# A change to a kernel

A Trainium2 kernel in raw Bass. Each change is traced through the code before it is run; then its result is given, and at the end why.

## The inputs

From the reference program:

~~~python
kernel_name = 'mk_macaron_d1_jaxref_r8_1f7a91'
~~~

The reference program's inputs, by name, type and shape:

~~~text
L0_attn_x: float32 [1, 2048, 128]
L0_attn_in_proj_w: float32 [128, 288]
L0_attn_conv_w: float32 [4, 1, 288]
L0_attn_conv_b: float32 [288]
L0_attn_theta: float32 [1, 1, 32, 4, 4]
L0_attn_decay_slopes: float32 [28]
L0_attn_anchor_slopes: float32 [4]
L0_attn_score_scale: float32 [32]
L0_attn_deriv_logits: float32 [3]
L0_attn_norm_scale: float32 [32]
L0_attn_W_re: float32 [16, 4]
L0_attn_W_im: float32 [16, 4]
L0_attn_out_proj_w: float32 [128, 128]
L0_ffn_gate_w: float32 [8, 128]
L0_ffn_gate_b: float32 [8]
L0_ffn_w1: float32 [8, 512, 128]
L0_ffn_b1: float32 [8, 512]
L0_ffn_w2: float32 [8, 128, 512]
L0_ffn_b2: float32 [8, 128]
~~~

## The kernel

This version passes the check below. Parts that the changes do not touch are left out, as marked.

~~~python
from contextlib import ExitStack
import numpy as np
import concourse.bass as bass
from concourse import mybir
F32 = mybir.dt.float32
BF16 = mybir.dt.bfloat16
I32 = mybir.dt.int32
ALU = mybir.AluOpType
ACT = mybir.ActivationFunctionType
AX = mybir.AxisListType
P = 128
L = 2048
D = 128
NT = L // P
GT = 4
NG = NT // GT
CH = GT * P
E = 8
HID = 512
HC = HID // P
NBLK = NT + E - 1
RING = 4
LEAD = 3
TURNS = (NBLK - LEAD - RING) // RING
K = 32
H = D // K
M = 4
A = 4
CK = 4
PAD = CK - 1
TOTAL = 2 * D + K
EPS = 1e-5
ROUND = 12582912.0
# ... lines 34 to 36 left out
S_DIV = 1.0 / (2.0 * H * M)
class Steps:
    def __init__(self, engine, semaphore):
        self.engine, self.semaphore, self.count = engine, semaphore, 0
    def did(self, instruction):
        self.count += 1
        instruction.then_inc(self.semaphore, 1)
    def wait(self):
        self.engine.wait_ge(self.semaphore, self.count)
    def then(self, instruction):
        self.did(instruction)
        self.wait()
def build(nc, x, gate_w, gate_b, w1, b1, w2, b2, in_w, conv_w, conv_b, theta, score_par, deriv,
          norm_scale, w_reim, out_w, out):
    with ExitStack() as ctx:
        def sb(name, shape, dt=F32):
            return ctx.enter_context(nc.sbuf_tensor(name, shape, dt))
        def pb(name, shape=(P, 512), dt=F32):
            return ctx.enter_context(nc.psum_tensor(name, list(shape), dt))
        def sem(name):
            return ctx.enter_context(nc.semaphore(name))
        sorted_rows = nc.dram_tensor("sorted_rows", (NBLK * P, D), F32, kind="Internal").ap()
        slot_rows = nc.dram_tensor("slot_rows", (NBLK * P, D), F32, kind="Internal").ap()
        sorted_v = sorted_rows.rearrange("(b p) d -> p b d", p=P)
# ... lines 61 to 69 left out
        cbv_sb = sb("cbv_sb", [P, 2])
        th_sb = sb("th_sb", [P, M])
        sp_sb = sb("sp_sb", [P, CK + 3])
        dl_sb = sb("dl_sb", [P, 3])
        dmix = sb("dmix", [P, 8])
        ns_sb = sb("ns_sb", [P, 2, M])
        wri_sb = sb("wri_sb", [P, 2, M, H])
        wbd_sb = sb("wbd_sb", [P, 2 * M, K, H])
        ow_sb = sb("ow_sb", [P, D])
        ident = sb("ident", [P, P])
        head_mask = sb("head_mask", [P, K])
        before = sb("before", [P, P], BF16)
        ones_b = sb("ones_b", [P, P], BF16)
        first_tile = sb("first_tile", [P, E, NT])
        rev_e = sb("rev_e", [P, E])
        ones_e = sb("ones_e", [P, E])
# ... lines 86 to 91 stand in the diff
        anchor = sb("anchor", [P, 4])
        head_i = sb("head_i", [P, 1], I32)
        xr = sb("xr", [P, NT, D])
        xn = sb("xn", [P, NT, D])
        yg = sb("yg", [P, NT, D])
        rows = sb("rows", [P, RING, D])
        res = sb("res", [P, NBLK, D])
        st = sb("st", [P, NT, 6])
        ln = sb("ln", [P, 8, NT])
# ... lines 101 to 106 left out
        cmp_b = sb("cmp_b", [1, NBLK, E])
        exp_f = sb("exp_f", [1, NBLK])
        exp_i = sb("exp_i", [1, NBLK], I32)
        xT = sb("xT", [P, PAD + L])
        xsT = sb("xsT", [P, 2, P])
        hb = sb("hb", [P, 2, HID])
        hT = sb("hT", [P, 2, HID])
        zs = sb("zs", [P, PAD + CH])
# ... lines 115 to 132 stand in the diff
        p_a = pb("p_a")
        p_b = pb("p_b")
        p_c = pb("p_c")
        p_d = pb("p_d")
        p_y = pb("p_y")
# ... lines 138 to 143 stand in the diff
        SQS = p_m[:, 3 * P:4 * P]
        s_x = [sem(f"s_x{g}") for g in range(NG)]
        s_small = sem("s_small")
# ... lines 147 to 149 left out
        s_zero = sem("s_zero")
# ... lines 151 to 158 left out
        th_ready = sem("th_ready")
        pre_dve = sem("pre_dve")
        pre_act = sem("pre_act")
        xn_ready = sem("xn_ready")
        xt_done = sem("xt_done")
        xT_ready = sem("xT_ready")
# ... lines 165 to 170 left out
        xsT_ready = sem("xsT_ready")
        h_done = sem("h_done")
        hb_ready = sem("hb_ready")
        th_done = sem("th_done")
        hT_ready = sem("hT_ready")
        y_done = sem("y_done")
# ... lines 177 to 182 stand in the diff
        pw_ready = sem("pw_ready")
        zv_done = sem("zv_done")
        zg_done = sem("zg_done")
        pwp_done = sem("pwp_done")
# ... lines 187 to 193 stand in the diff
        cos_ready = sem("cos_ready")
        g_ready = sem("g_ready")
        im_ready = sem("im_ready")
        re_ready = sem("re_ready")
        re_sums = sem("re_sums")
        im_sums = sem("im_sums")
        dmx_ready = sem("dmx_ready")
        sq_ready = sem("sq_ready")
        w_done = sem("w_done")
        sq_done = sem("sq_done")
        rs_ready = sem("rs_ready")
        rsp_done = sem("rsp_done")
        yt_ready = sem("yt_ready")
        o_done = sem("o_done")
# ... lines 208 to 213 left out
        def _(sp):
            x_v = x.rearrange("(n p) d -> p n d", p=P)
            out_v = out.rearrange("(n p) d -> p n d", p=P)
            for g in range(NG):
                sp.dma_start(xr[:, GT * g:GT * (g + 1), :], x_v[:, GT * g:GT * (g + 1), :]).then_inc(s_x[g], 16)
            for dst, src in ((gw_sb[:, :], gate_w), (gb_sb[:, :], gate_b.broadcast_to([P, E])),
                             (inw_sb[:, :], in_w),
                             (cw_sb[:, :, :].rearrange("p a b -> p (a b)"), conv_w.broadcast_to([P, CK * 2 * D])),
                             (cbv_sb[:, 0:1], conv_b[:, 0:D].rearrange("a p -> p a")),
                             (cbv_sb[:, 1:2], conv_b[:, D:2 * D].rearrange("a p -> p a")),
                             (th_sb[:, :], theta), (sp_sb[:, :], score_par),
                             (dl_sb[:, :], deriv.broadcast_to([P, 3])),
                             (ns_sb[:, :, :], norm_scale), (wri_sb[:, :, :, :], w_reim),
# ... lines 227 to 233 stand in the diff
            sp.dma_start(b2_sb[:, :, :].rearrange("p e d -> p (e d)"), b2.broadcast_to([P, E * D])).then_inc(s_b, 16)
            def blocks(f):
                b0 = NBLK * f
                def load(b, r):
                    sp.dma_start(rows[:, r % RING, :], sorted_v[:, bass.ds(b, 1), :].rearrange("p a d -> p (a d)")).then_inc(s_rows[r % RING], 16)
                def store(b):
                    sp.wait_ge(yb_ready, b + b0 + 1)
                    sp.dma_start(slot_v[:, bass.ds(b, 1), :], res[:, bass.ds(b, 1), :]).then_inc(s_store, 16)
                def turn(b, r):
                    sp.wait_ge(tx_done, b + b0 - RING + 1)
                    load(b, r)
                    if r > RING:
                        store(b - RING - 1)
                sp.wait_ge(s_scat, 16 * NT * (f + 1))
# ... lines 248 to 254 left out
                for b in range(NBLK - RING - 1, NBLK):
# ... lines 256 to 258 left out
            for g in range(NG):
                sp.wait_ge(x_ready, 2 * NG + g + 1)
                sp.dma_start(out_v[:, GT * g:GT * (g + 1), :], xr[:, GT * g:GT * (g + 1), :]).then_inc(s_out, 16)
            sp.wait_ge(s_out, 16 * NG)
        @block.gpsimd
        def _(pool):
            steps = Steps(pool, pool_step)
            g_ = nc.gpsimd
# ... lines 267 to 272 stand in the diff
            steps.did(g_.memset(first_tile[:, :, :], 1.0))
            steps.did(g_.memset(ones_e[:, :], 1.0))
            steps.did(g_.memset(carry[:, :, :], 0.0))
            steps.did(g_.memset(xT[:, 0:PAD], 0.0))
            steps.did(g_.iota(rev_e[:, :], pattern=[[-1, E]], base=E, channel_multiplier=0, allow_small_or_imprecise_dtypes=True))
            steps.did(g_.iota(blk_no[:, :], pattern=[[1, NBLK]], base=0, channel_multiplier=0, allow_small_or_imprecise_dtypes=True))
            steps.did(g_.iota(head_i[:, :], pattern=[[0, 1]], base=0, channel_multiplier=1))
            steps.did(g_.memset(expand[:, :], 1.0))
            steps.wait()
            steps.did(g_.affine_select(out=ident[:, :], in_=ident[:, :], compare_op=ALU.not_equal, fill=1.0, base=0,
                                       pattern=[[-1, P]], channel_multiplier=1))
            steps.did(g_.affine_select(out=before[:, :], in_=before[:, :], compare_op=ALU.is_ge, fill=0.0, base=-1,
# ... lines 285 to 288 left out
            g_.affine_select(out=head_mask[:, :], in_=head_mask[:, :], compare_op=ALU.is_ge, fill=0.0, base=H - 1,
                             pattern=[[H, K]], channel_multiplier=-1).then_inc(const_ready, 1)
# ... lines 291 to 300 left out
            g_.tensor_scalar(th_sb[:, :], th_sb[:, :], float(1 / (2 * np.pi)), 0.0, ALU.mult, ALU.add).then_inc(th_ready, 1)
# ... lines 302 to 308 left out
            def scatter(f):
                pool.wait_ge(slot_ready, f + 1)
                if f == 0:
                    pool.wait_ge(s_zero, 16)
                for n in range(NT):
                    g_.indirect_dma_start(out=sorted_rows[:, :], out_offset=bass.IndirectOffsetOnAxis(ap=slot_i[:, n:n + 1], axis=0),
                                          in_=xn[:, n, :], in_offset=None).then_inc(s_scat, 16)
            def gather(f):
                pool.wait_ge(s_store, 16 * NBLK * (f + 1))
                if f:
                    pool.wait_ge(x_ready, NG)
                for n in range(NT):
# ... lines 321 to 349 stand in the diff
        def _(act):
            steps = Steps(act, act_step)
            def to_free(q):
                g = q % NG
                act.wait_ge(xt_done, q + 1)
                nc.scalar.copy(xT[:, PAD + CH * g:PAD + CH * (g + 1)], p_t[:, :]).then_inc(xT_ready, 1)
            for g in range(NG):
                to_free(g)
            act.wait_ge(pre_dve, 1)
            nc.scalar.activation(ln1[:, 1:2], ln1[:, 0:1], ACT.Exp, scale=-1.0).then_inc(pre_act, 1)
            act.wait_ge(pre_dve, 2)
            nc.scalar.activation(dl_sb[:, :], dl_sb[:, :], ACT.Exp).then_inc(pre_act, 1)
            act.wait_ge(pre_dve, 3)
            nc.scalar.activation(tw[:, :], pos[:, :], ACT.Exp, scale=ln1[:, 0:1]).then_inc(pre_act, 1)
            def blocks(f):
# ... lines 365 to 376 stand in the diff
                copy_x(1, 1)
                for b in range(LEAD):
                    copy_x(b + 2, b + 2)
# ... lines 380 to 384 left out
                for b in range(NBLK - RING, NBLK):
                    if b + 2 < NBLK:
                        copy_x(b + 2, b + 2)
                    relu(b, b)
# ... lines 389 to 403 stand in the diff
                    act.wait_ge(im_ready, c)
# ... lines 405 to 411 stand in the diff
                    act.wait_ge(sq_done, c)
                act.wait_ge(re_sums, M * (c + 1))
                nc.scalar.activation(sq[:, 0:M, :], num[:, 0:M, :], ACT.Square).then_inc(sq_ready, 1)
                act.wait_ge(dmx_ready, c + 1)
                nc.scalar.activation(sq[:, 2 * M, :], dmx, ACT.Square, scale=float(np.sqrt(EPS / S_DIV / H))).then_inc(sq_ready, 1)
                act.wait_ge(im_sums, M * (c + 1))
                nc.scalar.activation(sq[:, M:2 * M, :], num[:, M:2 * M, :], ACT.Square).then_inc(sq_ready, 1)
            blocks(0)
# ... lines 420 to 456 stand in the diff
                g = q % NG
                pe.wait_ge(xT_ready, q + 1)
                if q >= 2 * NG:
                    pe.wait_ge(slot_ready, 1)
                for n in range(GT * g, GT * (g + 1)):
                    last = mm(LOG[:, n, :], xT[:, PAD + P * n:PAD + P * (n + 1)], gw_sb[:, :], start=True, stop=True)
                last.then_inc(lg_done, 1)
            def ranks(f):
                pe.wait_ge(oh_ready, f + 1)
                oh_v = oh[:, :, :].rearrange("p e n -> p (e n)")
                mm(p_m[:, P:2 * P], before[:, :], oh_v, start=True, stop=True)
                mm(p_m[:, 2 * P:3 * P], ones_b[:, :], oh_v, start=True, stop=True).then_inc(rank_done, 1)
            def blocks(f):
                b0 = NBLK * f
# ... lines 471 to 491 stand in the diff
                def expert_out(b, r, e):
                    pe.wait_ge(hT_ready, b + b0 + 1)
                    if r + b0 >= 2:
                        pe.wait_ge(yb_ready, b + b0 - 1)
                    for j in range(HC):
                        last = mm(p_ys[r % 2][:, 0:P], hT[:, r % 2, P * j:P * (j + 1)],
                                  w2_sb[:, bass.ds(e, 1), j, :].rearrange("p a d -> p (a d)"),
                                  start=(j == 0), stop=(j == HC - 1))
                    last.then_inc(y_done, 1)
# ... lines 501 to 523 left out
                for b in range(NBLK - RING, NBLK):
                    if b + 1 < NBLK:
                        e_h = expert(b + 1)
                    if b + 2 < NBLK:
                        turn_x(b + 2, b + 2)
                    if b + 1 < NBLK:
                        hidden(b + 1, b + 1, e_h)
                    e_y = expert(b - 1)
# ... lines 532 to 539 stand in the diff
            def project_values(c):
                if c >= 1:
                    pe.wait_ge(val_ready, c)
                for j in range(CK):
                    last = mm(p_a[:, :], cw_sb[:, j, 0:D], xT[:, CH * c + j:CH * c + j + CH], start=(j == 0), stop=(j == CK - 1))
                last.then_inc(zv_done, 1)
            def project_gates(c):
                if c >= 1:
                    pe.wait_ge(gate_ready, c)
                for j in range(CK):
                    last = mm(p_b[:, :], cw_sb[:, j, D:2 * D], xT[:, CH * c + j:CH * c + j + CH], start=(j == 0), stop=(j == CK - 1))
                last.then_inc(zg_done, 1)
# ... lines 552 to 595 stand in the diff
                turn(q)
                logits(q)
            ranks(0)
            blocks(0)
            turn(NG)
            turn(NG + 1)
# ... lines 602 to 633 stand in the diff
        def _(dve):
            steps = Steps(dve, dve_step)
            v = nc.vector
            ts, tt, stt = v.tensor_scalar, v.tensor_tensor, v.scalar_tensor_tensor
            def over(ap, n):
                return ap.rearrange("p (a m) -> p a m", a=1).broadcast_to([ap.shape[0], n, ap.shape[1]])
            def each(ap, n):
                return ap.rearrange("p (m a) -> p m a", a=1).broadcast_to([ap.shape[0], ap.shape[1], n])
            def rsqrt(y, a, t):
                steps.then(ts(y.bitcast(I32), a.bitcast(I32), -0.5, RSQRT_SEED, ALU.mult, ALU.add))
                for _ in range(3):
                    steps.then(stt(t, y, -0.5, y, ALU.mult, ALU.mult))
                    steps.then(tt(t, t, a, ALU.mult))
                    steps.then(stt(y, t, 1.5, y, ALU.add, ALU.mult))
            def half_sum(g, f):
# ... lines 649 to 679 stand in the diff
                steps.then(tt(by_token, LOG, over(gb_sb[:, :], NT), ALU.add))
                steps.then(v.tensor_reduce(mx[:, :], by_token, AX.X, ALU.max))
                steps.then(tt(rt[:, 0, :, :], lg[:, :, :], over(mx[:, :], E), ALU.is_equal))
                steps.then(tt(rt[:, 0, :, :], rt[:, 0, :, :], each(rev_e[:, :], NT), ALU.mult))
                steps.then(v.tensor_reduce(mx[:, :], rt[:, 0, :, :].rearrange("p e n -> p n e"), AX.X, ALU.max))
                tt(oh[:, :, :], rt[:, 0, :, :], over(mx[:, :], E), ALU.is_equal).then_inc(oh_ready, 1)
                dve.wait_ge(rank_done, f + 1)
                steps.then(v.tensor_tensor_scan(rt[:, 1, :, :].rearrange("p e n -> p (e n)"),
                                                first_tile[:, :, :].rearrange("p e n -> p (e n)"),
                                                p_m[:, 2 * P:3 * P], 0.0, ALU.mult, ALU.add))
                steps.did(tt(rt[:, 0, :, :], rt[:, 1, :, :], TOT, ALU.subtract))
                steps.then(ts(re8[:, 0, :], rt[:, 1, :, NT - 1], 1.0 / P, 0.5 - 1.0 / (2 * P), ALU.mult, ALU.add))
                steps.did(tt(rt[:, 0, :, :], rt[:, 0, :, :], RANK, ALU.add))
                steps.then(ts(re8[:, 0, :], re8[:, 0, :], ROUND_POS, ROUND_POS, ALU.add, ALU.subtract))
                steps.then(v.tensor_tensor_scan(re8[:, 1, :], ones_e[:, :], re8[:, 0, :], 0.0, ALU.mult, ALU.add))
                steps.did(tt(cmp_b[:, :, :], each(blk_no[:, :], E), over(re8[0:1, 1, :], NBLK), ALU.is_ge))
                steps.then(tt(re8[:, 2, :], re8[:, 1, :], re8[:, 0, :], ALU.subtract))
                steps.then(stt(rt[:, 0, :, :], each(re8[:, 2, :], NT), float(P), rt[:, 0, :, :], ALU.mult, ALU.add))
                steps.then(tt(rt[:, 0, :, :], rt[:, 0, :, :], oh[:, :, :], ALU.mult))
                steps.then(v.tensor_reduce(mx[:, :], rt[:, 0, :, :].rearrange("p e n -> p n e"), AX.X, ALU.add))
                v.tensor_copy(slot_i[:, :], mx[:, :]).then_inc(slot_ready, 1)
                steps.then(v.tensor_reduce(exp_f[:, :], cmp_b[:, :, :], AX.X, ALU.add))
                ts(exp_i[:, :], exp_f[:, :], float(E - 1), None, ALU.min).then_inc(ids_ready, 1)
                dve.wait_ge(ids_ready, f + 1)
            def blocks(f):
                b0 = NBLK * f
# ... lines 706 to 712 stand in the diff
                def add_b2(b, r):
                    e = dve.value_load(exp_i[0:1, bass.ds(b, 1)], min_val=0, max_val=E - 1)
                    dve.wait_ge(y_done, b + b0 + 1)
                    tt(res[:, bass.ds(b, 1), :].rearrange("p a d -> p (a d)"), p_ys[r % 2][:, 0:P],
                       b2_sb[:, bass.ds(e, 1), :].rearrange("p a d -> p (a d)"), ALU.add).then_inc(yb_ready, 1)
                if f == 0:
                    dve.wait_ge(s_b, 32)
                else:
                    dve.wait_ge(s_store, 16 * NBLK)
# ... lines 722 to 735 left out
            def prelude():
# ... lines 737 to 739 left out
                ts(ln1[:, 0:1].bitcast(I32), slope.bitcast(I32), 0x7FFFFFFF, None, ALU.bitwise_and).then_inc(pre_dve, 1)
                steps.then(v.tensor_reduce(dmix[:, 0:1], dl_sb[:, :], AX.X, ALU.max))
                ts(dl_sb[:, :], dl_sb[:, :], dmix[:, 0:1], None, ALU.subtract).then_inc(pre_dve, 1)
# ... lines 743 to 748 left out
                steps.then(ts(ln1[:, 2:3], ln1[:, 1:2], 2.0, None, ALU.add))
                steps.then(v.reciprocal(ln1[:, 2:3], ln1[:, 2:3]))
                steps.then(tt(ln1[:, 1:2], ln1[:, 1:2], ln1[:, 2:3], ALU.mult))
                steps.then(tt(ln1[:, 2:3], ln1[:, 1:2], ln1[:, 1:2], ALU.mult))
                steps.then(ts(ln1[:, 3:4], ln1[:, 2:3], 1.0 / 15, None, ALU.mult))
                for n in range(13, 1, -2):
                    steps.then(stt(ln1[:, 3:4], ln1[:, 3:4], 1.0 / n, ln1[:, 2:3], ALU.add, ALU.mult))
                steps.then(stt(ln1[:, 3:4], ln1[:, 3:4], 1.0, ln1[:, 1:2], ALU.add, ALU.mult))
                steps.then(ts(ln1[:, 4:5], slope, 0.0, None, ALU.max))
                stt(ln1[:, 0:1], ln1[:, 3:4], -2.0, ln1[:, 4:5], ALU.mult, ALU.subtract).then_inc(pre_dve, 1)
                dve.wait_ge(pre_act, 2)
# ... lines 760 to 830 stand in the diff
            blocks(0)
            for g in range(NG):
# ... lines 833 to 855 stand in the diff
                half_sum(g, 1)
def kernel(**inputs):
    import concourse.bacc as _bacc
    from concourse.bass_utils import run_bass_kernel_spmd as _run
    a = {k.removeprefix("L0_"): np.asarray(v) for k, v in inputs.items()}
    wri = np.stack([a["attn_W_re"].reshape(H, M, H), a["attn_W_im"].reshape(H, M, H)], axis=1)
    slopes = np.concatenate([a["attn_decay_slopes"], a["attn_anchor_slopes"]])
    ns = a["attn_norm_scale"].reshape(2, H, M).transpose(1, 0, 2)
    heads = np.concatenate([a["attn_conv_w"].reshape(CK, TOTAL)[:, 2 * D:], a["attn_conv_b"][None, 2 * D:],
                            a["attn_score_scale"][None], slopes[None]]).T
    arrays = {
        "x": a["attn_x"].reshape(L, D),
# ... lines 868 to 891 left out
~~~

## The check

Each version is built for the chip and then run in the instruction-level simulator with its race detector on. The run must end, and the outputs must be finite and agree with the reference within bounds. A version can fail by a data race, a semaphore race, a deadlock, NaN or inf, wrong values, a read of memory that it has not written, or a refusal by the build. The simulator fills memory that was never written with NaN and refuses most reads of bytes that still belong to an earlier tile.

## Change 1, to the kernel above

~~~diff
--- before.py
+++ after.py
@@ -86,6 +86,7 @@
         blk_no = sb("blk_no", [1, NBLK])
         zeros = sb("zeros", [P, D])
         half_pi = sb("half_pi", [P, 1])
+        round_c = sb("round_c", [P, 1])
         expand = sb("expand", [P, P])
         pos = sb("pos", [P, CH])
         tw = sb("tw", [P, CH])
@@ -115,18 +116,19 @@
         sx = sb("sx", [P, CH])
         pw = sb("pw", [P, CH])
         val = sb("val", [P, 2, CH])
-        gate = sb("gate", [P, 3, CH])
+        gate = sb("gate", [P, NG, CH])
         ub = sb("ub", [P, M, CH])
         vb = sb("vb", [P, M, CH])
         sn = res[:, 0:NT, :].rearrange("p n d -> p (n d)").rearrange("p (m t) -> p m t", m=M)
         cs = sb("cs", [P, M, CH])
         ga, g_sb = hb[:, 0, :], hb[:, 1, :]
         dmx, ygt = hT[:, 0, :], hT[:, 1, :]
+        imb = yg[:, :, :].rearrange("p n d -> p (n d)").rearrange("p (m t) -> p m t", m=M)
         num = sb("num", [P, 2 * M + 1, CH])
         carry = sb("carry", [P, 2 * M + 1, 1])
         sq = sb("sq", [P, 2 * M + 1, CH])
-        nw = sb("nw", [P, 4, P])
-        rs = sb("rs", [P, GT, K, H])
+        nw = sb("nw", [P, 3, P + GT])
+        rs = rows[:, :, :].rearrange("p n (k h) -> p n k h", h=H)
         ln1 = sb("ln1", [P, 5])
         p_t = pb("p_t")
         p_m = pb("p_m")
@@ -138,6 +140,7 @@
         p_x = pb("p_x")
         p_h, p_ht = (p_a, p_b), (p_c, p_d)
         p_xs, p_ys = (p_x, p_t), (p_y, p_m)
+        p_hd = (p_y, p_x)
         LOG = p_m[:, 0:P].rearrange("p (n e) -> p n e", e=E)
         RANK = p_m[:, P:2 * P].rearrange("p (e n) -> p e n", e=E)
         TOT = p_m[:, 2 * P:3 * P].rearrange("p (e n) -> p e n", e=E)
@@ -177,6 +180,7 @@
         yb_ready = sem("yb_ready")
         x_ready = sem("x_ready")
         zs_ready = sem("zs_ready")
+        dmix_ready = sem("dmix_ready")
         s_done = sem("s_done")
         sx_ready = sem("sx_ready")
         ex_ready = sem("ex_ready")
@@ -187,7 +191,10 @@
         pwp_used = sem("pwp_used")
         val_ready = sem("val_ready")
         gate_ready = sem("gate_ready")
-        uv_ready = sem("uv_ready")
+        u_ready = sem("u_ready")
+        v_ready = sem("v_ready")
+        poly_ready = sem("poly_ready")
+        sqs_ready = sem("sqs_ready")
         r_ready = sem("r_ready")
         abs_ready = sem("abs_ready")
         sin_ready = sem("sin_ready")
@@ -227,7 +234,7 @@
                              (ow_sb[:, :], out_w)):
                 sp.dma_start(dst, src).then_inc(s_small, 16)
             sp.wait_ge(const_ready, 1)
-            sp.dma_start(sorted_v, zeros[:, :].rearrange("p (a d) -> p a d", a=1).broadcast_to([P, NBLK, D])).then_inc(s_zero, 16)
+            sp.dma_start(sorted_v, zeros[:, 0:D].rearrange("p (a d) -> p a d", a=1).broadcast_to([P, NBLK, D])).then_inc(s_zero, 16)
             sp.dma_start(w1_sb[:, :, :], w1).then_inc(s_w1, 16)
             sp.dma_start(b1_sb[:, :, :].rearrange("p e h -> p (e h)"), b1.broadcast_to([P, E * HID])).then_inc(s_b, 16)
             sp.dma_start(w2_sb[:, :, :, :], w2).then_inc(s_w2, 16)
@@ -267,6 +274,7 @@
             g_.memset(zeros[:, :], 0.0).then_inc(const_ready, 1)
             steps.did(g_.memset(ident[:, :], 0.0))
             steps.did(g_.memset(half_pi[:, :], float(np.pi / 2)))
+            steps.did(g_.memset(round_c[:, :], ROUND))
             steps.did(g_.memset(head_mask[:, :], 1.0))
             steps.did(g_.memset(before[:, :], 1.0))
             steps.did(g_.memset(ones_b[:, :], 1.0))
@@ -321,29 +329,43 @@
                     g_.indirect_dma_start(out=yg[:, n, :], out_offset=None, in_=slot_rows[:, :],
                                           in_offset=bass.IndirectOffsetOnAxis(ap=slot_i[:, n:n + 1], axis=0)).then_inc(s_gat[n // GT], 16)
             def phases(c):
+                x_c = val[:, c % 2, :]
                 pool.wait_ge(val_ready, c + 1)
-                pool.wait_ge(th_ready, 1)
-                if c >= 1:
-                    pool.wait_ge(sin_ready, c)
+                if c >= 1:
                     pool.wait_ge(cos_ready, c)
+                    pool.wait_ge(g_ready, c)
+                else:
+                    pool.wait_ge(dmix_ready, 1)
+                    pool.wait_ge(th_ready, 1)
                 for m in range(M):
-                    g_.tensor_scalar(ub[:, m, :], val[:, c % 2, :], th_sb[:, m:m + 1], 0.0, ALU.mult, ALU.add).then_inc(uv_ready, 1)
-                    g_.tensor_scalar(vb[:, m, :], val[:, c % 2, :], th_sb[:, m:m + 1], ROUND, ALU.mult, ALU.add).then_inc(uv_ready, 1)
+                    g_.tensor_scalar(ub[:, m, :], x_c, th_sb[:, m:m + 1], 0.0, ALU.mult, ALU.add).then_inc(u_ready, 1)
+                steps.then(g_.tensor_scalar(ga, x_c, dmix[:, 6:7], dmix[:, 4:5], ALU.mult, ALU.add))
+                g_.tensor_tensor(ga, ga, x_c, ALU.mult).then_inc(poly_ready, 1)
             def imag(c):
                 pool.wait_ge(g_ready, c + 1)
                 pool.wait_ge(sin_ready, c + 1)
                 if c >= 1:
-                    pool.wait_ge(sq_ready, 3 * c)
-                    pool.wait_ge(w_done, c)
-                g_.tensor_tensor(num[:, M:2 * M, :], sn[:, :, :],
+                    pool.wait_ge(im_sums, M * c)
+                else:
+                    pool.wait_ge(x_ready, NG)
+                g_.tensor_tensor(imb, sn[:, :, :],
                                  g_sb.rearrange("p (a n) -> p a n", a=1).broadcast_to([P, M, CH]), ALU.mult).then_inc(im_ready, 1)
+            def add_squares(c):
+                pool.wait_ge(sq_ready, 3 * (c + 1))
+                steps.then(g_.tensor_tensor(sq[:, 0:4, :], sq[:, 0:4, :], sq[:, 4:8, :], ALU.add))
+                steps.then(g_.tensor_tensor(sq[:, 0:2, :], sq[:, 0:2, :], sq[:, 2:4, :], ALU.add))
+                g_.tensor_tensor(sq[:, 0, :], sq[:, 0, :], sq[:, 1, :], ALU.add).then_inc(sqs_ready, 1)
             scatter(0)
             gather(0)
             phases(0)
+            imag(0)
+            phases(1)
             for c in range(NG):
-                imag(c)
+                add_squares(c)
                 if c + 1 < NG:
-                    phases(c + 1)
+                    imag(c + 1)
+                if c + 2 < NG:
+                    phases(c + 2)
             scatter(1)
             gather(1)
         @block.scalar
@@ -365,12 +387,12 @@
                 b0 = NBLK * f
                 def copy_x(b, r):
                     act.wait_ge(tx_done, b + b0 + 1)
-                    if r + b0 >= 2:
+                    if isinstance(b, int) and r + b0 >= 2:
                         act.wait_ge(h_done, b + b0 - 1)
                     nc.scalar.copy(xsT[:, r % 2, :], p_xs[r % 2][:, 0:P]).then_inc(xsT_ready, 1)
                 def relu(b, r):
                     act.wait_ge(th_done, b + b0 + 1)
-                    if r + b0 >= 2:
+                    if isinstance(b, int) and r + b0 >= 2:
                         act.wait_ge(y_done, b + b0 - 1)
                     nc.scalar.activation(hT[:, r % 2, :], p_ht[r % 2][:, :], ACT.Relu).then_inc(hT_ready, 1)
                 copy_x(0, 0)
@@ -389,15 +411,23 @@
             def values(c):
                 act.wait_ge(zv_done, c + 1)
                 if c >= 2:
-                    act.wait_ge(uv_ready, 2 * M * (c - 1))
-                    act.wait_ge(dmx_ready, c - 1)
+                    act.wait_ge(poly_ready, c - 1)
                 nc.scalar.activation(val[:, c % 2, :], p_a[:, :], ACT.Identity, bias=cbv_sb[:, 0:1]).then_inc(val_ready, 1)
+            def score_copy(i):
+                h = slice(64 * i, 64 * (i + 1))
+                act.wait_ge(s_done, i + 1)
+                nc.scalar.copy(zs[h, 0:PAD], p_y[h, 0:PAD]).then_inc(zs_ready, 1)
+                nc.scalar.copy(zs[h, PAD:PAD + CH], p_x[h, :]).then_inc(zs_ready, 1)
+            def score_exp(i):
+                h = slice(64 * i, 64 * (i + 1))
+                act.wait_ge(sx_ready, i + 1)
+                nc.scalar.activation(sx[h, :], sx[h, :], ACT.Exp).then_inc(ex_ready, 1)
             def gates(c):
                 act.wait_ge(zg_done, c + 1)
-                if c >= 3:
-                    act.wait_ge(yt_ready, c - 2)
-                nc.scalar.activation(gate[:, c % 3, :], p_b[:, :], ACT.Silu, bias=cbv_sb[:, 1:2]).then_inc(gate_ready, 1)
+                nc.scalar.activation(gate[:, c, :], p_b[:, :], ACT.Silu, bias=cbv_sb[:, 1:2]).then_inc(gate_ready, 1)
             def trig(c):
+                act.wait_ge(u_ready, M * (c + 1))
+                nc.scalar.activation(vb[:, :, :], ub[:, :, :], ACT.Identity, bias=round_c[:, :]).then_inc(v_ready, 1)
                 act.wait_ge(r_ready, c + 1)
                 nc.scalar.activation(ub[:, :, :], vb[:, :, :], ACT.Abs).then_inc(abs_ready, 1)
                 if c >= 1:
@@ -405,7 +435,7 @@
                 nc.scalar.activation(sn[:, :, :], vb[:, :, :], ACT.Sin, scale=-TWO_PI).then_inc(sin_ready, 1)
                 act.wait_ge(abs_ready, c + 1)
                 if c >= 1:
-                    act.wait_ge(re_ready, c)
+                    act.wait_ge(re_sums, M * c)
                 nc.scalar.activation(cs[:, :, :], ub[:, :, :], ACT.Sin, scale=-TWO_PI, bias=half_pi[:, :]).then_inc(cos_ready, 1)
             def squares(c):
                 if c >= 1:
@@ -420,37 +450,36 @@
             to_free(NG)
             to_free(NG + 1)
             values(0)
+            score_copy(0)
+            score_exp(0)
+            gates(0)
+            trig(0)
             to_free(NG + 2)
             values(1)
             to_free(NG + 3)
-            act.wait_ge(s_done, 1)
-            nc.scalar.copy(zs[:, 0:PAD], p_y[:, 0:PAD]).then_inc(zs_ready, 1)
-            nc.scalar.copy(zs[:, PAD:PAD + CH], p_x[:, :]).then_inc(zs_ready, 1)
-            act.wait_ge(sx_ready, 1)
-            nc.scalar.activation(sx[:, :], sx[:, :], ACT.Exp).then_inc(ex_ready, 1)
-            gates(0)
-            trig(0)
+            score_copy(1)
+            score_exp(1)
             gates(1)
-            for c in range(NG):
-                squares(c)
+            for c in range(NG + 2):
+                if c < NG:
+                    squares(c)
                 if c + 1 < NG:
                     trig(c + 1)
-                if c >= 1:
-                    to_free(2 * NG + c - 1)
                 if c + 2 < NG:
                     values(c + 2)
                     gates(c + 2)
-            to_free(3 * NG - 1)
+                if c >= 2:
+                    to_free(2 * NG + c - 2)
             blocks(1)
         @block.tensor
         def _(pe):
             mm = nc.tensor.matmul
             pe.wait_ge(const_ready, 2)
             def turn(q):
-                pe.wait_ge(xn_ready, GT * (q + 1))
                 if q >= 1:
                     pe.wait_ge(xT_ready, q)
                 for n in range(GT):
+                    pe.wait_ge(xn_ready, GT * q + n + 1)
                     last = nc.tensor.transpose(p_t[:, P * n:P * (n + 1)], xn[:, GT * (q % NG) + n, :], ident[:, :])
                 last.then_inc(xt_done, 1)
             def logits(q):
@@ -471,21 +500,15 @@
                 def turn_x(b, r):
                     loads = f * ((NBLK - r % RING + RING - 1) // RING) + r // RING + 1
                     pe.wait_ge(s_rows[r % RING], 16 * loads + (b - r) * (16 // RING))
-                    if r + b0 >= 2:
-                        pe.wait_ge(xsT_ready, b + b0 - 1)
                     nc.tensor.transpose(p_xs[r % 2][:, 0:P], rows[:, r % RING, :], ident[:, :]).then_inc(tx_done, 1)
                 def expert(b):
                     return pe.value_load(exp_i[0:1, bass.ds(b, 1)], min_val=0, max_val=E - 1)
                 def hidden(b, r, e):
                     pe.wait_ge(xsT_ready, b + b0 + 1)
-                    if r + b0 >= 2:
-                        pe.wait_ge(hb_ready, b + b0 - 1)
                     mm(p_h[r % 2][:, :], xsT[:, r % 2, :], w1_sb[:, bass.ds(e, 1), :].rearrange("p a h -> p (a h)"),
                        start=True, stop=True).then_inc(h_done, 1)
                 def turn_h(b, r):
                     pe.wait_ge(hb_ready, b + b0 + 1)
-                    if r + b0 >= 2:
-                        pe.wait_ge(hT_ready, b + b0 - 1)
                     for j in range(HC):
                         last = nc.tensor.transpose(p_ht[r % 2][:, P * j:P * (j + 1)], hb[:, r % 2, P * j:P * (j + 1)], ident[:, :])
                     last.then_inc(th_done, 1)
@@ -532,8 +555,10 @@
                     turn_h(b, b)
                     expert_out(b - 1, b - 1, e_y)
                 expert_out(NBLK - 1, NBLK - 1, expert(NBLK - 1))
-            def scores():
-                for c in range(NG):
+            def scores(i):
+                if i:
+                    pe.wait_ge(zs_ready, 2)
+                for c in range(2 * i, 2 * i + 2):
                     mm(p_x[K * c:K * (c + 1), :], inw_sb[:, 2 * D:TOTAL], xT[:, PAD + CH * c:PAD + CH * (c + 1)], start=True, stop=True)
                     last = mm(p_y[K * c:K * (c + 1), 0:PAD], inw_sb[:, 2 * D:TOTAL], xT[:, CH * c:CH * c + PAD], start=True, stop=True)
                 last.then_inc(s_done, 1)
@@ -552,44 +577,44 @@
             def spread(dst, src):
                 return nc.tensor.transpose(dst, src.rearrange("p k h -> p (k h)"), ident[:, :])
             def weights(c):
-                pe.wait_ge(pw_ready, 1)
+                pe.wait_ge(pw_ready, 1 + c // 2)
                 if c >= 1:
                     pe.wait_ge(pwp_used, c)
                 rows_c = slice(K * c, K * (c + 1))
                 mm(p_c[:, :], expand[rows_c, :], pw[rows_c, :], start=True, stop=True).then_inc(pwp_done, 1)
             def heads(c):
-                if c >= 1:
-                    pe.wait_ge(yt_ready, c)
+                if c >= 2:
+                    pe.wait_ge(yt_ready, c - 1)
+                else:
+                    pe.wait_ge(zs_ready, 4)
                 for i in range(2 * M):
                     if i == 0:
                         pe.wait_ge(re_sums, M * (c + 1))
                     if i == M:
                         pe.wait_ge(im_sums, M * (c + 1))
-                    last = mm(p_y[:, :], wbd_sb[:, i, :, :].rearrange("p k h -> p (k h)"), num[:, i, :],
+                    last = mm(p_hd[c % 2][:, :], wbd_sb[:, i, :, :].rearrange("p k h -> p (k h)"), num[:, i, :],
                               start=(i == 0), stop=(i == 2 * M - 1))
                 last.then_inc(w_done, 1)
             def square_sums(c):
-                pe.wait_ge(sq_ready, 3 * (c + 1))
+                pe.wait_ge(sqs_ready, c + 1)
                 if c >= 1:
                     pe.wait_ge(rs_ready, c)
                 for n in range(GT):
-                    for i in range(2 * M + 1):
+                    for i in (0, 2 * M):
                         last = mm(SQS[:, K * n:K * (n + 1)], sq[:, i, P * n:P * (n + 1)], head_mask[:, :],
                                   start=(i == 0), stop=(i == 2 * M))
                 last.then_inc(sq_done, 1)
             def spread_rs(c):
                 pe.wait_ge(rs_ready, c + 1)
                 if c >= 1:
-                    pe.wait_ge(yt_ready, c)
+                    pe.wait_ge(x_ready, NG + c)
                 for n in range(GT):
                     last = spread(p_d[:, P * n:P * (n + 1)], rs[:, n, :, :])
                 last.then_inc(rsp_done, 1)
             def outputs(c):
                 pe.wait_ge(yt_ready, c + 1)
-                if c >= 1:
-                    pe.wait_ge(x_ready, NG + c)
                 for n in range(GT):
-                    last = mm(p_x[:, P * n:P * (n + 1)], ygt[:, P * n:P * (n + 1)], ow_sb[:, :], start=True, stop=True)
+                    last = mm(p_d[:, P * n:P * (n + 1)], ygt[:, P * n:P * (n + 1)], ow_sb[:, :], start=True, stop=True)
                 last.then_inc(o_done, 1)
             pe.wait_ge(s_small, N_SMALL)
             for q in range(NG):
@@ -602,32 +627,35 @@
             pe.wait_ge(wbd_ready, 2 * M)
             pe.wait_ge(xT_ready, NG + 1)
             project_values(0)
+            pe.wait_ge(xT_ready, NG + 2)
+            scores(0)
+            project_gates(0)
+            weights(0)
             turn(NG + 2)
-            pe.wait_ge(xT_ready, NG + 2)
             project_values(1)
             turn(NG + 3)
             pe.wait_ge(xT_ready, 2 * NG)
-            scores()
-            project_gates(0)
-            weights(0)
+            scores(1)
             project_gates(1)
             weights(1)
-            for c in range(NG):
-                heads(c)
-                square_sums(c)
-                if c >= 1:
-                    turn(2 * NG + c - 1)
+            for c in range(NG + 2):
+                if 1 <= c <= NG:
+                    square_sums(c - 1)
+                if c < NG:
+                    heads(c)
                 if c + 2 < NG:
                     project_values(c + 2)
                     project_gates(c + 2)
-                spread_rs(c)
+                if 1 <= c <= NG:
+                    spread_rs(c - 1)
+                if c >= 2:
+                    turn(2 * NG + c - 2)
+                if 1 <= c <= NG:
+                    outputs(c - 1)
                 if c + 2 < NG:
                     weights(c + 2)
-                if c >= 1:
-                    logits(2 * NG + c - 1)
-                outputs(c)
-            turn(3 * NG - 1)
-            logits(3 * NG - 1)
+                if c >= 2:
+                    logits(2 * NG + c - 2)
             ranks(1)
             blocks(1)
         @block.vector
@@ -649,31 +677,35 @@
                 dve.wait_ge(s_gat[g], 16 * GT * (f + 1))
                 t = slice(GT * g, GT * (g + 1))
                 stt(xr[:, t, :], yg[:, t, :], 0.5, xr[:, t, :], ALU.mult, ALU.add).then_inc(x_ready, 1)
-            def norm(q, n0, nt):
+            def moments(n0, nt, var, loads=False):
                 tiles = slice(0, nt)
                 for n in range(nt):
-                    if q == 0 and n % GT == 0:
+                    if loads and n % GT == 0:
                         dve.wait_ge(s_x[n // GT], 16)
                     steps.did(v.bn_stats(st[:, n, :], xr[:, n0 + n, :]))
                 steps.wait()
                 steps.did(tt(ln[:, 0, tiles], st[:, tiles, 1], st[:, tiles, 4], ALU.subtract))
                 steps.did(tt(ln[:, 1, tiles], st[:, tiles, 1], st[:, tiles, 4], ALU.add))
-                steps.did(tt(ln[:, 2, tiles], st[:, tiles, 2], st[:, tiles, 5], ALU.add))
-                steps.wait()
+                steps.then(tt(ln[:, 2, tiles], st[:, tiles, 2], st[:, tiles, 5], ALU.add))
                 steps.did(stt(ln[:, 3, tiles], ln[:, 0, tiles], 0.25, ln[:, 0, tiles], ALU.mult, ALU.mult))
                 steps.did(ts(ln[:, 4, tiles], ln[:, 1, tiles], 0.5, None, ALU.mult))
-                steps.then(ts(ln[:, 5, tiles], ln[:, 2, tiles], 1.0 / D, EPS, ALU.mult, ALU.add))
-                steps.then(tt(ln[:, 5, tiles], ln[:, 5, tiles], ln[:, 3, tiles], ALU.add))
-                rsqrt(ln[:, 6, tiles], ln[:, 5, tiles], ln[:, 7, tiles])
+                steps.then(ts(ln[:, 2, tiles], ln[:, 2, tiles], 1.0 / D, EPS, ALU.mult, ALU.add))
+                steps.then(tt(var, ln[:, 2, tiles], ln[:, 3, tiles], ALU.add))
+            def normalise(q, n0, nt, rstd):
                 if q == NG:
                     dve.wait_ge(s_scat, 16 * NT)
                     dve.wait_ge(xt_done, NG)
                 if q >= 2 * NG:
                     dve.wait_ge(xt_done, 2 * NG)
                 for n in range(nt):
-                    ts(xn[:, n0 + n, :], xr[:, n0 + n, :], ln[:, 4, n:n + 1], ln[:, 6, n:n + 1],
+                    ts(xn[:, n0 + n, :], xr[:, n0 + n, :], ln[:, 4, n:n + 1], rstd[:, n:n + 1],
                        ALU.subtract, ALU.mult).then_inc(xn_ready, 1)
                 dve.wait_ge(xn_ready, GT * q + nt)
+            def norm(q, n0, nt):
+                tiles = slice(0, nt)
+                moments(n0, nt, ln[:, 5, tiles], loads=(q == 0))
+                rsqrt(ln[:, 6, tiles], ln[:, 5, tiles], ln[:, 7, tiles])
+                normalise(q, n0, nt, ln[:, 6, :])
             def route(f):
                 dve.wait_ge(lg_done, NG * (f + 1))
                 by_token = lg[:, :, :].rearrange("p e n -> p n e")
@@ -706,7 +738,7 @@
                 def add_b1(b, r):
                     e = dve.value_load(exp_i[0:1, bass.ds(b, 1)], min_val=0, max_val=E - 1)
                     dve.wait_ge(h_done, b + b0 + 1)
-                    if r + b0 >= 2:
+                    if isinstance(b, int) and r + b0 >= 2:
                         dve.wait_ge(th_done, b + b0 - 1)
                     tt(hb[:, r % 2, :], p_h[r % 2][:, :], b1_sb[:, bass.ds(e, 1), :].rearrange("p a h -> p (a h)"),
                        ALU.add).then_inc(hb_ready, 1)
@@ -760,71 +792,81 @@
                 steps.then(v.tensor_reduce(dmix[:, 1:2], dl_sb[:, :], AX.X, ALU.add))
                 steps.then(v.reciprocal(dmix[:, 2:3], dmix[:, 1:2]))
                 steps.then(ts(dmix[:, 3:6], dl_sb[:, :], dmix[:, 2:3], None, ALU.mult))
-                steps.then(ts(dmix[:, 6:7], dmix[:, 5:6], -1.0, None, ALU.mult))
-            def score_weights():
-                tap = lambda j: sp_sb[:, j:j + 1]
-                dve.wait_ge(zs_ready, 2)
-                steps.then(ts(sx[:, :], zs[:, PAD:PAD + CH], tap(CK - 1), sp_sb[:, CK:CK + 1], ALU.mult, ALU.add))
+                ts(dmix[:, 6:7], dmix[:, 5:6], -1.0, None, ALU.mult).then_inc(dmix_ready, 1)
+                dve.wait_ge(dmix_ready, 1)
+            def score_weights(i):
+                h = slice(64 * i, 64 * (i + 1))
+                tap = lambda j: sp_sb[h, j:j + 1]
+                dve.wait_ge(zs_ready, 2 * (i + 1))
+                steps.then(ts(sx[h, :], zs[h, PAD:PAD + CH], tap(CK - 1), sp_sb[h, CK:CK + 1], ALU.mult, ALU.add))
                 for j in range(CK - 1):
-                    steps.then(stt(sx[:, :], zs[:, j:j + CH], tap(j), sx[:, :], ALU.mult, ALU.add))
-                steps.then(ts(sx[:, :], sx[:, :], sp_sb[:, CK + 1:CK + 2], -20.0, ALU.mult, ALU.max))
-                ts(sx[:, :], sx[:, :], 20.0, None, ALU.min).then_inc(sx_ready, 1)
-                dve.wait_ge(ex_ready, 1)
+                    steps.then(stt(sx[h, :], zs[h, j:j + CH], tap(j), sx[h, :], ALU.mult, ALU.add))
+                steps.then(ts(sx[h, :], sx[h, :], sp_sb[h, CK + 1:CK + 2], -20.0, ALU.mult, ALU.max))
+                ts(sx[h, :], sx[h, :], 20.0, None, ALU.min).then_inc(sx_ready, 1)
+            def time_weights(i):
+                h = slice(64 * i, 64 * (i + 1))
+                dve.wait_ge(ex_ready, i + 1)
                 dve.wait_ge(pre_act, 3)
-                tt(pw[:, :], sx[:, :], tw[:, :], ALU.mult).then_inc(pw_ready, 1)
+                tt(pw[h, :], sx[h, :], tw[h, :], ALU.mult).then_inc(pw_ready, 1)
             def reduce_phase(c):
-                dve.wait_ge(uv_ready, 2 * M * (c + 1))
+                dve.wait_ge(v_ready, c + 1)
                 stt(vb[:, :, :], vb[:, :, :], ROUND, ub[:, :, :], ALU.subtract, ALU.subtract).then_inc(r_ready, 1)
             def envelope(c):
-                x_c = val[:, c % 2, :]
-                dve.wait_ge(val_ready, c + 1)
-                steps.then(ts(ga, x_c, dmix[:, 6:7], dmix[:, 4:5], ALU.mult, ALU.add))
-                steps.then(tt(ga, ga, x_c, ALU.mult))
+                dve.wait_ge(poly_ready, c + 1)
                 dve.wait_ge(pwp_done, c + 1)
                 if c >= 1:
                     dve.wait_ge(im_ready, c)
-                    dve.wait_ge(re_ready, c)
                 stt(g_sb, ga, dmix[:, 3:4], p_c[:, :], ALU.add, ALU.mult).then_inc(g_ready, 1)
-                v.tensor_tensor_scan(num[:, 2 * M, :], p_c[:, :], ga, carry[:, 2 * M, :], ALU.add, ALU.bypass).then_inc(pwp_used, 1)
+                if c >= 1:
+                    dve.wait_ge(dmx_ready, c)
+                v.tensor_tensor_scan(num[:, 2 * M, :], p_c[:, :], tw[:, :], carry[:, 2 * M, :], ALU.add, ALU.bypass).then_inc(pwp_used, 1)
                 dve.wait_ge(pwp_used, c + 1)
+                steps.then(v.tensor_copy(carry[:, 2 * M, :], num[:, 2 * M, CH - 1:CH]))
                 if c >= 1:
                     dve.wait_ge(sq_ready, 3 * c)
                 ts(dmx, num[:, 2 * M, :], 1e-4, None, ALU.max).then_inc(dmx_ready, 1)
             def running_sums(c):
                 dve.wait_ge(cos_ready, c + 1)
                 dve.wait_ge(g_ready, c + 1)
+                tt(cs[:, :, :], cs[:, :, :], over(g_sb, M), ALU.mult).then_inc(re_ready, 1)
+                dve.wait_ge(re_ready, c + 1)
                 if c >= 1:
                     dve.wait_ge(sq_ready, 3 * c)
                     dve.wait_ge(w_done, c)
-                tt(num[:, 0:M, :], cs[:, :, :], over(g_sb, M), ALU.mult).then_inc(re_ready, 1)
-                dve.wait_ge(re_ready, c + 1)
                 for m in range(M):
-                    v.tensor_tensor_scan(num[:, m, :], num[:, m, :], num[:, m, :], carry[:, m, :], ALU.add, ALU.bypass).then_inc(re_sums, 1)
+                    v.tensor_tensor_scan(num[:, m, :], cs[:, m, :], cs[:, m, :], carry[:, m, :], ALU.add, ALU.bypass).then_inc(re_sums, 1)
                 dve.wait_ge(im_ready, c + 1)
-                for m in range(M, 2 * M):
-                    v.tensor_tensor_scan(num[:, m, :], num[:, m, :], num[:, m, :], carry[:, m, :], ALU.add, ALU.bypass).then_inc(im_sums, 1)
+                for m in range(M):
+                    v.tensor_tensor_scan(num[:, M + m, :], imb[:, m, :], imb[:, m, :], carry[:, M + m, :], ALU.add, ALU.bypass).then_inc(im_sums, 1)
                 dve.wait_ge(re_sums, M * (c + 1))
                 dve.wait_ge(im_sums, M * (c + 1))
-                steps.then(v.tensor_copy(carry[:, :, :], num[:, :, CH - 1:CH]))
-            def scale(c):
-                dve.wait_ge(sq_done, c + 1)
-                steps.then(ts(nw[:, 0, :], SQS, S_DIV, None, ALU.mult))
-                if c >= 1:
-                    dve.wait_ge(rsp_done, c)
-                rsqrt(nw[:, 1, :], nw[:, 0, :], nw[:, 2, :])
-                v.tensor_copy(rs[:, :, :, :].rearrange("p n k h -> p (n k) h"), each(nw[:, 1, :], H)).then_inc(rs_ready, 1)
+                steps.then(v.tensor_copy(carry[:, 0:2 * M, :], num[:, 0:2 * M, CH - 1:CH]))
+            def tail(c_rs, c_ln):
+                if c_ln is not None:
+                    dve.wait_ge(o_done, c_ln + 1)
+                    t = slice(GT * c_ln, GT * (c_ln + 1))
+                    tt(xr[:, t, :], xr[:, t, :], p_d[:, :].rearrange("p (n d) -> p n d", d=D), ALU.add).then_inc(x_ready, 1)
+                    dve.wait_ge(x_ready, NG + c_ln + 1)
+                    moments(GT * c_ln, GT, nw[:, 0, P:P + GT])
+                if c_rs is not None:
+                    dve.wait_ge(sq_done, c_rs + 1)
+                    steps.then(ts(nw[:, 0, 0:P], SQS, S_DIV, None, ALU.mult))
+                used = slice(0 if c_rs is not None else P, P + GT if c_ln is not None else P)
+                rsqrt(nw[:, 1, used], nw[:, 0, used], nw[:, 2, used])
+                if c_rs is not None:
+                    if c_rs >= 1:
+                        dve.wait_ge(rsp_done, c_rs)
+                    v.tensor_copy(rs[:, :, :, :].rearrange("p n k h -> p (n k) h"), each(nw[:, 1, 0:P], H)).then_inc(rs_ready, 1)
+                if c_ln is not None:
+                    normalise(2 * NG + c_ln, GT * c_ln, GT, nw[:, 1, P:P + GT])
             def gated(c):
                 dve.wait_ge(rsp_done, c + 1)
                 dve.wait_ge(gate_ready, c + 1)
                 if c >= 1:
                     dve.wait_ge(o_done, c)
-                steps.then(tt(ygt, gate[:, c % 3, :], p_d[:, :], ALU.mult))
+                steps.then(tt(ygt, gate[:, c, :], p_d[:, :], ALU.mult))
                 dve.wait_ge(w_done, c + 1)
-                tt(ygt, ygt, p_y[:, :], ALU.mult).then_inc(yt_ready, 1)
-            def add_heads(c):
-                dve.wait_ge(o_done, c + 1)
-                t = slice(GT * c, GT * (c + 1))
-                tt(xr[:, t, :], xr[:, t, :], p_x[:, :].rearrange("p (n d) -> p n d", d=D), ALU.add).then_inc(x_ready, 1)
+                tt(ygt, ygt, p_hd[c % 2][:, :], ALU.mult).then_inc(yt_ready, 1)
             norm(0, 0, NT)
             route(0)
             prelude()
@@ -833,23 +875,23 @@
                 half_sum(g, 0)
                 dve.wait_ge(x_ready, g + 1)
                 norm(NG + g, GT * g, GT)
-            score_weights()
-            reduce_phase(0)
-            envelope(0)
-            for c in range(NG):
-                running_sums(c)
+                if g == 1:
+                    score_weights(0)
+                    reduce_phase(0)
+                    time_weights(0)
+                    envelope(0)
+            score_weights(1)
+            time_weights(1)
+            for c in range(NG + 2):
+                if c < NG:
+                    running_sums(c)
                 if c + 1 < NG:
                     reduce_phase(c + 1)
                     envelope(c + 1)
                 if c >= 1:
-                    add_heads(c - 1)
-                    dve.wait_ge(x_ready, NG + c)
-                    norm(2 * NG + c - 1, GT * (c - 1), GT)
-                scale(c)
-                gated(c)
-            add_heads(NG - 1)
-            dve.wait_ge(x_ready, 2 * NG)
-            norm(3 * NG - 1, GT * (NG - 1), GT)
+                    tail(c - 1 if c <= NG else None, c - 2 if c >= 2 else None)
+                if 1 <= c <= NG:
+                    gated(c - 1)
             route(1)
             blocks(1)
             for g in range(NG):
~~~

### Trace

1. Hunks in order.
 - `round_c` added; `gate` 3→NG slots; `imb` aliases `yg`; `nw` becomes [P,3,132]; `rs` aliases `rows`; `p_hd = (p_y, p_x)`.
 - Semaphores: `uv_ready` splits into `u_ready`/`v_ready`; `dmix_ready`, `poly_ready`, `sqs_ready` are new.
 - SP: `zeros[:, 0:D]`, the same bytes.
 - Pool: `round_c` memset; `phases` makes `ub` and the polynomial `ga`; `imag` writes `imb`; `add_squares` folds `sq`.
 - ACT: in-loop waits gated by `isinstance(b, int)`; scores in halves; `vb` made on ACT; order skewed.
 - PE: three waits removed in `blocks`; `turn` waits per tile; heads alternate banks; outputs go to `p_d`.
 - DVE: `norm` split; `tail` merges the two rsqrt chains; scans go from `cs`/`imb` to `num`; order skewed.

2. Shapes and space. `rows` is [P,4,128], and 128 = 32·4, so `rs[:, n, :, :]` fits. `yg` is 16·128 = 2048 = 4·512. `gate` gains 2 KiB, the old `rs` gives back 2 KiB, and `nw` shrinks from 512 to 396 floats. Growth is negligible.

3. Do the waits removed from `blocks` leave overwrites open? The steady PE order shown in the last turns is `turn_x(b+2)`, `hidden(b+1)`, `turn_h(b)`, `expert_out(b-1)`. Take block 6. `turn_x(6)` overwrites the bank copied for block 4; `hidden(4)` came before it and waited for that copy. `hidden(6)` follows `turn_h(4)`, which waited for `hb_ready` of block 4. `turn_h(6)` follows `expert_out(4)`, which waited for `hT_ready` of block 4. All three are covered.
 On the consumer side, `copy_x(6)` waits for `turn_x(6)`, issued after `hidden(4)`; `add_b1(6)` waits for `hidden(6)`, after `turn_h(4)`; `relu(6)` waits for `turn_h(6)`, after `expert_out(4)`. The Trainium skill states that matmuls start and complete in program order, so each count proves the older reader finished. The first PE turns are left out.

4. Entry to `blocks(1)`. `outputs(3)` waited `yt_ready` 4, so `p_x` is free; `logits(3*NG-1)` waited `xT_ready`, so `p_t` is free, and ACT's earlier reads of `p_a`/`p_b` precede that increment. `turn(3*NG-1)` waited `xn_ready`, issued after the last `tail` read `p_d`. SP reloads `rows` only after the second scatter, which waits `slot_ready` 2, far after the last `spread_rs`.

5. Score halves. `scores(0)` writes partitions 0–63 of `p_x` and `p_y` from xT chunks 0 and 1, after `xT_ready` NG+2 = 6. ACT copies give `zs_ready` 2; `scores(1)` waits for exactly that, so ACT and PE never overlap in those banks. `heads(0)` and `heads(1)` wait `zs_ready` 4. `weights(c)` waits `pw_ready` 1,1,2,2: c = 0,1 use partitions 0–63 only. All ACT and DVE operands of a half start at the same partition, 0 or 64.

6. Can the prologue stall? ACT after `values(0)` needs `s_done` 1, `sx_ready` 1, `zg_done` 1, `u_ready` 4, `r_ready` 1. PE issues `project_values(0)`, `scores(0)`, `project_gates(0)`, then `weights(0)`, which needs `pw_ready` 1. DVE at g == 1 does `score_weights(0)`, `reduce_phase(0)`, `time_weights(0)`, `envelope(0)`. Pool's `phases(0)` needs `val_ready` 1, `dmix_ready` and `th_ready`, all earlier. `imag(0)` waits `x_ready` 4, given at g == 3; `envelope(0)` needs only `phases(0)`. ACT then frees NG+2 and PE continues. No cycle.

7. Middle trip c = 2. DVE `running_sums(2)` needs `im_ready` 3 (`imag(2)`, after `add_squares(1)` and so `sq_ready` 6), `cos_ready` 3 (ACT trip 1), `w_done` 2 (`heads(1)`). `envelope(3)` needs `poly_ready` 4 (`phases(3)`, pool loop 1), `pwp_done` 4 (`weights(3)`, PE trip 1), `sq_ready` 9 (`squares(2)`). That square needs `sq_done` 2, from `square_sums(1)`, which needs `sqs_ready` 2 and `rs_ready` 1; DVE's `tail(0, None)` gave the latter in trip 1. Then `tail(1, 0)` needs `o_done` 1 from PE trip 1 and raises `x_ready` to 5 before waiting `sq_done` 2; `spread_rs(1)` needs `x_ready` 5 and `rs_ready` 2. Finally `turn(8)` needs `xn_ready`, written late in that same `tail`, after `rs_ready`. It progresses.

8. Last trips. c = 4 runs `tail(3, 2)`, `gated(3)`; c = 5 runs `tail(None, 3)` with `used` = 128:132. PE trip 5 does only turn and logits 11. ACT's `to_free(11)` is in its trip 5. Counts end at `x_ready` 8, as SP expects.

9. Is `p_m` read by DVE while `logits` writes LOG? `spread_rs(c-1)` waits `rs_ready` c, after DVE read SQS, and precedes `logits(2*NG+c-2)`; the next SQS write follows on PE. `p_d` alternates under `yt_ready` and `x_ready`. A head bank is rewritten after `yt_ready` c-1, when `gated(c-2)` has read it.

10. Shared SBUF bytes. `ga`: `phases` waits `g_ready` c; the scan now takes `tw` as its bypassed operand, written before `pre_act` 3. `ub`: `cos_ready` c. `vb`: rewritten after `u_ready`, and pool had waited `sin_ready` c in `imag(c-1)`. `cs`: cosine waits `re_sums` M·c. `imb`: `im_sums` M·c, first trip `x_ready` NG. `sq`: ACT waits `sq_done` c, behind `sqs_ready`. `val`: `poly_ready` c-1. `nw[:, 1]` is rewritten after `rsp_done` proved the `rs` copy done.

11. Values. The nine-term sum becomes a fold of eight (4→2→1) plus slot 8, with start at i = 0 and stop at 2M. `carry[:, 2*M]` is now copied in `envelope`, before the next scan. Rounding moves to ACT as u + ROUND; the skill describes its affine as a single-rounding fused add, and a whole-turn difference would cancel in the sine. `round_c` is set before pool's `steps.wait()`, and `u_ready` orders ACT after it. Pool touches only SBUF, so its new operands are legal as to memory.

12. Weighing. No fault was found. The riskiest new access is the unguarded overwrite in the dynamic block loop, closed by PE completion order and the waits in `hidden`, `turn_h` and `expert_out`; next is `imb` over `yg`, closed by `pool.wait_ge(x_ready, NG)`. The forecast is a pass, with residual doubt over the unprinted loop lines.

Verdict before the run: it passes the check (chance of passing: 82 in 100).

### Result

The version passed the check.

## Why change 1 passed

A near version failed with a data race:

~~~text
RaceCondition: Single-core race (core 0)
WRITE(yg) without proper synchronization with prior op WRITE(yg) that updates s_gat2 to 16, but this WRITE only waited on s_gat2 >= 0. The prior op is SDMA packets on SWDGE queue 0 (qPoolDynamic) engines 0,1,2,3,4,5,6,7,8,9,10,11,12,13,14,15 (#24 on engine 0).
Prior Instruction I-480 :  PL DMACopy out=[dt.float32@yg_set+1024:[[2048, 128], [1, 128]]] in=[dt.float32@slot_rows_set:[[128, 2944], [1, 128]], dt.int32@slot_i_set+8:[[16, 128], [1, 1]], R[Pool_last_index_478]] queue=qPoolDynamic mode=Copy oob_is_err=True cce_op=AluOpType.bypass single_packet=False ant_dge_precooked=False  update:S[s_gat2]+=16
[cut]
~~~

From that version to this one:

~~~diff
--- before.py
+++ after.py
@@ -347,4 +347,6 @@
                 if c >= 1:
                     pool.wait_ge(im_sums, M * c)
+                else:
+                    pool.wait_ge(x_ready, NG)
                 g_.tensor_tensor(imb, sn[:, :, :],
                                  g_sb.rearrange("p (a n) -> p a n", a=1).broadcast_to([P, M, CH]), ALU.mult).then_inc(im_ready, 1)
~~~

The change could most easily have broken at `imb`, a view over all of `yg`. `gather(0)` fills `yg` by 16 Pool DMAs, four to each `s_gat[g]`. Pool issues them and never waits for them itself. Only `half_sum(g, 0)` waits, for 16·4 = 64, then reads its group and increments `x_ready`.

`imag(0)` otherwise waits for `g_ready` 1 and `sin_ready` 1. `envelope(0)` raises `g_ready` at g == 1, after `half_sum(0, 0)` and `half_sum(1, 0)`. That path covers groups 0 and 1 and says nothing of `s_gat[2]` or `s_gat[3]`. `pool.wait_ge(x_ready, NG)` waits for 4, so all four groups have landed and been read before `imb` is written.

The near version lacks that line. Its message names an earlier gather at `yg_set+1024`: 1024/128 = 8, the first tile of group 2, with `s_gat2` waited only to 0. The message cuts off the second instruction; it is likely the `imb` write of `imag(0)`, the instruction directly below the differing lines.

The deciding rule is on the skill's DMA page: only the full completion count shows that data has landed, and issuing from the same engine is no substitute. The counts come from the code.

On a chip. No chip run of this version is shown, and a pass in the simulator leaves that open.

The trace in hindsight. The forecast was right. Step 10 decided it: "first trip `x_ready` NG", with step 6 placing `x_ready` 4 at g == 3. Step 12 ranked this access second.

Step 6 says "`envelope(0)` needs only `phases(0)`". It also waits for `pwp_done` 1, hence `weights(0)` and `pw_ready` 1 from `time_weights(0)`, which DVE issues earlier, so there is still no cycle.

Step 8 says "Counts end at `x_ready` 8, as SP expects". SP waits for `2 * NG + g + 1`, that is 9 to 12; `half_sum(g, 1)` adds the last four.

Step 3 rests partly on left-out loop lines. The pass settles, for the simulator, its doubt over the removed block waits.

To carry over. When a buffer filled by DMA gathers is reused as scratch, check that the first overwrite waits, directly or through a consumer's semaphore, for every gather group and its last read, not just the groups consumed before an early producer's signal.
